# A change to a kernel

A Trainium2 kernel in raw Bass. Each change is traced through the code before it is run; then its result is given, and at the end why.

## The inputs

From the reference program:

~~~python
kernel_name = 'mk_adaln_d1_jaxref_r8_0735a8'
_drawn_inputs = setup_inputs
def setup_inputs(seed: int=0):
    np.random.seed(seed)
    _w = jnp.asarray
    def _L0_attn_setup():
        import jax, jax.numpy as jnp
        import numpy as np
        B, T, D = (4, 512, 128)
        def _ssm(v, A, C):
            decay = jax.nn.sigmoid(A)
            vT = jnp.swapaxes(v, 0, 1)
            def step(h, vt):
                h = decay * h + vt
                return (h, h)
            h0 = jnp.zeros(vT.shape[1:], dtype=v.dtype)
            _, hs = jax.lax.scan(step, h0, vT)
            return jnp.swapaxes(hs, 0, 1) * C
        key = jax.random.key(seed)
        ks = jax.random.split(key, 7)
        s_in = 1.0 / np.sqrt(D)
        return {'x': jax.random.normal(ks[0], (B, T, D), dtype=jnp.float32), 'W_in': jax.random.uniform(ks[1], (D, 2 * D), jnp.float32, -s_in, s_in), 'b_in': jax.random.uniform(ks[2], (2 * D,), jnp.float32, -s_in, s_in), 'A': jax.random.normal(ks[3], (D,), dtype=jnp.float32), 'C': jax.random.normal(ks[4], (D,), dtype=jnp.float32), 'W_out': jax.random.uniform(ks[5], (D, D), jnp.float32, -s_in, s_in), 'b_out': jax.random.uniform(ks[6], (D,), jnp.float32, -s_in, s_in)}
    _L0_attn_in = _L0_attn_setup()
    def _L0_ffn_setup():
        import jax, jax.numpy as jnp
        import numpy as np
        THRESHOLD = 0.1
        key = jax.random.key(seed)
        k1, k2, k3 = jax.random.split(key, 3)
        B, S, D, E = (4, 512, 128, 8)
        inputs = jax.random.normal(k1, (B, S, D), dtype=jnp.float32)
        gate_w = jax.random.normal(k2, (D, E), dtype=jnp.float32) * 0.02
        gate_b = jnp.zeros((E,), dtype=jnp.float32)
        expert_w = jax.random.normal(k3, (E, D, D), dtype=jnp.float32) * 0.02
        expert_b = jnp.zeros((E, D), dtype=jnp.float32)
        return {'inputs': inputs, 'gate_w': gate_w, 'gate_b': gate_b, 'expert_w': expert_w, 'expert_b': expert_b}
    _L0_ffn_in = _L0_ffn_setup()
    _L0_c = _w((lambda *s: np.random.randn(*s).astype(np.float32) * 0.05)(8, 128))
    _L0_wmod = _w((lambda *s: np.random.randn(*s).astype(np.float32) * 0.05)(128, 6 * 128) * 128 ** (-0.5))
    _d = {'L0_attn_x': _L0_attn_in['x'], 'L0_attn_W_in': _L0_attn_in['W_in'], 'L0_attn_b_in': _L0_attn_in['b_in'], 'L0_attn_A': _L0_attn_in['A'], 'L0_attn_C': _L0_attn_in['C'], 'L0_attn_W_out': _L0_attn_in['W_out'], 'L0_attn_b_out': _L0_attn_in['b_out'], 'L0_ffn_gate_w': _L0_ffn_in['gate_w'], 'L0_ffn_gate_b': _L0_ffn_in['gate_b'], 'L0_ffn_expert_w': _L0_ffn_in['expert_w'], 'L0_ffn_expert_b': _L0_ffn_in['expert_b'], 'L0_c': _L0_c, 'L0_wmod': _L0_wmod}
    _x0 = _d['L0_attn_x']
    _d['L0_attn_x'] = jax.random.normal(jax.random.fold_in(jax.random.key(seed), 1), (8, 1024, 128), dtype=_x0.dtype)
    del _x0
    return _d
def setup_inputs(seed=0):
    import zlib
    import numpy as np
    out = dict(_drawn_inputs(seed))
    spreads = {'L0_ffn_gate_b': (0.0, 0.8), 'L0_ffn_expert_b': (0.0, 0.777)}
    factors = {'L0_attn_b_in': 3.692, 'L0_attn_b_out': 4.289, 'L0_ffn_gate_w': 4.616}
    for name, (base, spread) in spreads.items():
        noise = np.random.default_rng([zlib.crc32(name.encode()), seed]).standard_normal(out[name].shape)
        drawn = base * np.exp(spread * noise) if base else spread * noise
        out[name] = jnp.asarray(drawn.astype(out[name].dtype))
    for name, factor in factors.items():
        out[name] = (out[name] * factor).astype(out[name].dtype)
    return out
~~~

## The kernel

This version passes the check below. Parts that the changes do not touch are left out, as marked.

~~~python
# ... lines 1 to 10 stand in the diff
P = 128
TILES = 4
GROUP = TILES * P
# ... lines 14 to 20 stand in the diff
DVE_HALF = 7
PART = 32
def adaln_kernel(nc, x_d, w_in_d, b_in_d, a_d, c_skip_d, w_out_d, b_out_d, gate_w_d, gate_b_d,
                 expert_w_d, expert_b_d, cond_d, wmod_d, out_d):
    batches, seq, d = x_d.shape
    experts = gate_w_d.shape[1]
    groups = batches * seq // GROUP
    per_batch = seq // GROUP
    assert d == P and experts == 8 and per_batch == 2 and groups % SLOTS == 0
    TE = TILES * experts
    first_looped, looped = 1, groups - SLOTS
    x_g = x_d.rearrange("b t d -> (b t) d").rearrange("(g j p) d -> g p j d", j=TILES, p=P)
    out_g = out_d.rearrange("b t d -> (b t) d").rearrange("(g j p) d -> g p j d", j=TILES, p=P)
    with ExitStack() as ctx:
        def sb(name, shape, dt=F32):
            return ctx.enter_context(nc.sbuf_tensor(name, shape, dt))
        def bank(name):
            return ctx.enter_context(nc.psum_tensor(name, [P, 512], F32))
        def sem(name):
            return ctx.enter_context(nc.semaphore(name))
        ident = sb("ident", [P, P])
        w_in = sb("w_in", [P, 2 * P])
        wmod = sb("wmod", [P, 6 * P])
        w_out = sb("w_out", [P, P])
# ... lines 45 to 51 stand in the diff
        expert_b = sb("expert_b", [3 * TE, TILES * P])
        expert_b_parts = sb("expert_b_parts", [3 * TE, TILES * P], F32R)
        cond = sb("cond", [batches, P])
        cond_tanh = sb("cond_tanh", [batches, P])
# ... lines 56 to 63 left out
        decay = sb("decay", [P, 1])
# ... lines 65 to 71 left out
        b_v_parts = sb("b_v_parts", [3 * PART, P], BF16)
        ones_bf = sb("ones_bf", [3 * PART, GROUP], BF16)
        gab_parts = sb("gab_parts", [3 * PART, P], BF16)
        pick_bf = sb("pick_bf", [3 * PART, batches, P], BF16)
# ... lines 76 to 80 left out
        x_in = sb("x_in", [P, SLOTS, GROUP])
        x1 = sb("x1", [P, SLOTS, GROUP])
        xn1 = sb("xn1", [P, 2, GROUP])
        xn2 = sb("xn2", [P, 2, GROUP])
        h1_t = sb("h1_t", [P, 2, GROUP])
        h2_t = sb("h2_t", [P, 2, GROUP])
        h2_hi = sb("h2_hi", [P, 2, GROUP], F32R)
        h2_lo = sb("h2_lo", [P, 2, GROUP], F32R)
        hs = sb("hs", [P, 2, GROUP])
        gate_th = sb("gate_th", [P, 2, GROUP])
# ... lines 91 to 104 stand in the diff
        l_sum = sb("l_sum", [P, TILES])
        keep = sb("keep", [P, TILES, experts])
        w_sum = sb("w_sum", [P, TILES])
        w_inv = sb("w_inv", [P, TILES])
        w_kept = sb("w_kept", [P, TILES, experts])
        wts = sb("wts", [P, 2, TILES, experts])
        w_parts = sb("w_parts", [P, 3, TE], F32R)
        w_parts_t = sb("w_parts_t", [3 * TE, 2, P], F32R)
        z = sb("z", [P, 2, TILES, experts, P])
        mix = sb("mix", [P, 2, TILES, P])
        mix_g = sb("mix_g", [P, 2, TILES, P])
        ring = [bank(f"ring{r}") for r in range(RING)]
        bank_a = bank("bank_a")
        bank_b = bank("bank_b")
        bank_v = bank("bank_v")
# ... lines 120 to 122 left out
        late_in = sem("late_in")
# ... lines 124 to 130 left out
        hi_ready = sem("hi_ready")
        gb_ready = sem("gb_ready")
        picks_ready = sem("picks_ready")
        silu2_ready = sem("silu2_ready")
# ... lines 135 to 140 stand in the diff
        silu_t_done = sem("silu_t_done")
        mod_done = sem("mod_done")
        ga_done = sem("ga_done")
# ... lines 144 to 150 stand in the diff
        xn1_ready = sem("xn1_ready")
        xn2_ready = sem("xn2_ready")
        xt_ready = sem("xt_ready")
        h1_ready = sem("h1_ready")
        v_ready = sem("v_ready")
        g_ready = sem("g_ready")
        scan_done = sem("scan_done")
        gate_done = sem("gate_done")
        y_ready = sem("y_ready")
        o_ready = sem("o_ready")
        x1_ready = sem("x1_ready")
        x1t_ready = sem("x1t_ready")
# ... lines 163 to 173 stand in the diff
        bias_ready = sem("bias_ready")
# ... lines 175 to 181 stand in the diff
        out_ready = sem("out_ready")
        out_sent = sem("out_sent")
        x1_free = sem("x1_free")
        block = ctx.enter_context(nc.Block())
        def steps(eng, step, first, last):
            for s in range(first, first_looped):
                step(s, 0)
            with eng.Fori(0, looped // SLOTS) as i:
                for s in range(first_looped, first_looped + SLOTS):
                    step(s, i)
            for s in range(first_looped + looped, last + 1):
                step(s, 0)
        def wait_apart(eng, *waits):
            waits = [(semaphore, v if isinstance(v, int) else eng.to_reg(v)) for semaphore, v in waits]
            eng.wait_ge(ident_ready, 1)
            for semaphore, value in waits:
                eng.wait_ge(semaphore, value)
# ... lines 199 to 202 left out
        def slot_of(buf, g):
            if isinstance(g, int):
                return by_tile(buf[:, g % SLOTS, :])
            return buf[:, bass.ds(g % SLOTS, 1), :].rearrange("p s (j n) -> p (s j) n", j=TILES)
        @block.sync
        def _(sp):
            def arrived(g):
                sp.wait_ge(x_loaded, 16 * (g + 1))
                sp.sem_inc(x_ready, 1)
            def load(g):
                sp.dma_start(slot_of(x_in, g), x_g[g]).then_inc(x_loaded, 16)
            def refill(g):
                arrived(g + SLOTS - 1)
                wait_apart(sp, (x1_ready, g + 1))
                sp.dma_start(slot_of(x_in, g), x_g[g + SLOTS]).then_inc(x_loaded, 16)
            def store(g):
                wait_apart(sp, (out_ready, g + 1))
                sp.dma_start(out_g[g], slot_of(x1, g)).then_inc(out_sent, 16)
                sp.wait_ge(out_sent, 16 * (g + 1))
                sp.sem_inc(x1_free, 1)
            load(0)
            sp.sem_inc(x1_free, SLOTS)
            sp.dma_start(cond[:, :], cond_d).then_inc(cond_in, 16)
            sp.dma_start(wmod[:, :], wmod_d).then_inc(cond_in, 16)
            sp.dma_start(w_in[:, :], w_in_d).then_inc(early_in, 16)
            for g in range(1, SLOTS):
                arrived(g - 1)
                load(g)
            head = 3
            for g in range(head):
                refill(g)
            with sp.Fori(0, groups - SLOTS - head) as g:
# ... lines 235 to 241 stand in the diff
        @block.gpsimd
        def _(pool):
            nc.gpsimd.memset(ident[:, :], 0.0).then_inc(ident_zero, 1)
            nc.gpsimd.memset(expert_b[:, :], 0.0).then_inc(zeroed, 1)
            pool.wait_ge(ident_zero, 1)
            nc.gpsimd.affine_select(out=ident[:, :], in_=ident[:, :], compare_op=ALU.not_equal,
                                    fill=1.0, base=0, pattern=[[-1, P]],
# ... lines 249 to 262 stand in the diff
                    pool.wait_ge(e_used[k % RING], 2 * g + k // RING + 1 + 2 * q)
                nc.gpsimd.tensor_tensor(z[:, g % 2, t, 0:4, :], z[:, g % 2, t, 0:4, :],
                                        z[:, g % 2, t, 4:8, :], ALU.add).then_inc(pair_added, 1)
            def step(s, i):
                q = SLOTS * i
                g1, g0, gt = s + 1, s, s - 1
                E, T = 0 <= g0 < groups, 0 <= gt < groups
                if g1 >= 2:
                    if g1 < groups:
                        wait_apart(pool, (rstd_ready, g1 + 3 + q), (x1t_ready, g1 - 1 + q))
                else:
                    pool.wait_ge(rstd_ready, g1 + 3)
                if 0 <= g1 < groups:
                    norm(x1, g1 % SLOTS, xn2, g1, 0).then_inc(xn2_ready, 1)
                if 0 <= g1 + 2 < groups:
                    if g1 >= 0:
                        wait_apart(pool, (xt_ready, g1 + 1 + q))
                    norm(x_in, (g1 + 2) % SLOTS, xn1, g1, TILES).then_inc(xn1_ready, 1)
                if E:
                    fold(g0, 0, q)
                    fold(g0, 1, q)
                if T:
                    wait_apart(pool, (mix_ready, gt + 1 + q))
                    if gt == 0:
                        pool.wait_ge(gb_ready, 1)
                    b = gt // per_batch + (SLOTS // per_batch) * i
                    nc.gpsimd.tensor_tensor(
                        mix_g[:, gt % 2], mix[:, gt % 2],
                        gb_all[:, bass.ds(b, 1), :].to_broadcast([P, TILES, P]),
                        ALU.mult).then_inc(mixg_ready, 1)
                if E:
                    pool.wait_ge(pair_added, 4 * g0 + 2 + 4 * q)
                    nc.gpsimd.tensor_tensor(z[:, g0 % 2, 0:2, 0:2, :], z[:, g0 % 2, 0:2, 0:2, :],
                                            z[:, g0 % 2, 0:2, 2:4, :], ALU.add).then_inc(pair_added, 1)
                    fold(g0, 2, q)
                if s == -3:
                    pool.wait_ge(hi_ready, 1)
                    nc.gpsimd.tensor_tensor(expert_w_lo[:, :], expert_w[:, :],
                                            expert_w_hi[:, :].bitcast(F32),
                                            ALU.subtract).then_inc(lo_ready, 1)
            steps(pool, step, -3, groups)
        @block.scalar
        def _(act):
            def column(v):
                return v.rearrange("(p o) -> p o", o=1)
            def row(v):
                return v.rearrange("(o n) -> o n", o=1)
            act.dma_start(a_col[:, :], column(a_d)).then_inc(early_in, 16)
            act.dma_start(b_gate[:, :], column(b_in_d[P:2 * P])).then_inc(early_in, 16)
            act.dma_start(c_col[:, :], column(c_skip_d)).then_inc(early_in, 16)
            act.dma_start(b_v_row[:, :], row(b_in_d[0:P])).then_inc(early_in, 16)
# ... lines 314 to 320 stand in the diff
                    expert_w_d[4 * h:4 * h + 4].rearrange("e d n -> d e n")).then_inc(late_in, 16)
            act.wait_ge(cond_in, 32)
            act.wait_ge(early_in, 16 * 6)
            nc.scalar.activation(cond_tanh[:, :], cond[:, :], ACT.Tanh, scale=0.5)
# ... lines 325 to 330 left out
            for part in range(3):
                for t in range(TILES):
                    r = part * TE + t * experts
                    act.dma_start(expert_b[r:r + experts, t * P:(t + 1) * P], expert_b_d).then_inc(bias_in, 16)
            def late_prep():
                act.wait_ge(late_in, 16 * 5)
# ... lines 337 to 340 left out
                for h in range(2):
                    last = nc.scalar.copy(gb_all[:, 4 * h:4 * h + 4, :],
                                          ring[2 + h][:, :].rearrange("p (b n) -> p b n", b=4))
                last.then_inc(gb_ready, 1)
            def mod(k, b):
                return mod_cols[:, k, bass.ds(b, 1)]
            def weigh(g0, k, q):
                r, t, h = k % RING, k // 2, k % 2
                act.wait_ge(e_ready[r], 2 * g0 + k // RING + 1 + 2 * q)
                for e in range(4 * h, 4 * h + 4):
                    last = nc.scalar.activation(
                        z[:, g0 % 2, t, e, :], ring[r][:, (e % 4) * P:(e % 4 + 1) * P], ACT.Copy,
                        scale=wts[:, g0 % 2, t, e:e + 1])
                last.then_inc(e_used[r], 1)
            def step(s, i):
                q = SLOTS * i
                g2, g1, g0, gt = s + 2, s + 1, s, s - 1
                bq = (SLOTS // per_batch) * i
                A, B, E, T = 0 <= g2 < groups, 0 <= g1 < groups, 0 <= g0 < groups, 0 <= gt < groups
                if s == -2:
                    late_prep()
                if T:
                    weigh(gt, 6, q)
                if A:
# ... lines 365 to 367 left out
                    nc.scalar.activation(gate_th[:, g2 % 2, :], bank_g[:, :], ACT.Tanh,
                                         bias=b_gate_half[:, 0:1], scale=0.5).then_inc(gate_done, 1)
# ... lines 370 to 374 left out
                if B:
                    if g1 >= 2:
                        wait_apart(act, (x1t_ready, g1 + 1 + q), (h2_split, g1 - 1 + q),
                                   (e_ready[RING - 1], 2 * g1 - 2 + 2 * q))
                    else:
                        act.wait_ge(x1t_ready, g1 + 1)
                    b = g1 // per_batch + bq
                    nc.scalar.activation(h2_t[:, g1 % 2, :], bank_b[:, :], ACT.Identity,
                                         bias=mod(2, b), scale=mod(3, b))
                    nc.scalar.activation(h2_hi[:, g1 % 2, :], bank_b[:, :], ACT.Identity,
# ... lines 385 to 389 left out
                if 0 <= g2 + 1 < groups:
# ... lines 391 to 396 left out
                    b = (g2 + 1) // per_batch + bq
                    nc.scalar.activation(h1_t[:, (g2 + 1) % 2, :], bank_a[:, :], ACT.Identity,
                                         bias=mod(0, b), scale=mod(1, b)).then_inc(h1_ready, 1)
                if E:
                    act.wait_ge(wt_ready, g0 + 1 + q)
                    nc.scalar.copy(w_parts_t[:, g0 % 2, :], bank_g[0:3 * TE, 0:P]).then_inc(wt_copied, 1)
                if B:
                    act.wait_ge(sub_ready, g1 + 1 + q)
                    nc.scalar.activation(l_exp[:, :, :], l_sub[:, :, :], ACT.Exp).then_inc(exp_ready, 1)
            steps(act, step, -3, groups)
        @block.vector
        def _(dve):
            vec = nc.vector
            made = [0]
            def prep(ins):
                made[0] += 1
                ins.then_inc(prep_step, 1)
                dve.wait_ge(prep_step, made[0])
            def split_rows(src, rest, mid, dst, n):
                prep(vec.tensor_copy(dst[0:n, :], src))
                prep(vec.tensor_tensor(rest, src, dst[0:n, :], ALU.subtract))
                prep(vec.tensor_copy(dst[PART:PART + n, :], rest))
                prep(vec.tensor_copy(mid, dst[PART:PART + n, :]))
                prep(vec.tensor_tensor(rest, rest, mid, ALU.subtract))
                return vec.tensor_copy(dst[2 * PART:2 * PART + n, :], rest)
            def picks():
                one_hot = ident[0:batches, 0:batches].unsqueeze(2).to_broadcast([batches, batches, P])
# ... lines 424 to 426 left out
                for part in range(3):
                    last = vec.tensor_copy(pick_bf[PART * part:PART * part + batches, :, :], one_hot)
                last.then_inc(picks_ready, 1)
            def modulation():
                dve.wait_ge(mod_done, 1)
                for k, plus in ((0, 0.0), (1, 1.0), (2, 0.0), (3, 1.0)):
                    last = vec.tensor_scalar(mod_cols[:, k, :], bank_b[:, k * batches:(k + 1) * batches],
                                             plus, None, ALU.add)
                last.then_inc(mod_ready, 1)
                dve.wait_ge(mod_done, 2)
                rows = bank_v[0:batches, 0:2 * P]
                prep(vec.tensor_scalar(g_sign[:, :], rows, 0.0, 2.0, ALU.is_ge, ALU.mult))
                prep(vec.tensor_scalar(g_sign[:, :], g_sign[:, :], -1.0, None, ALU.add))
                prep(vec.tensor_tensor(g_abs[:, :], g_sign[:, :], rows, ALU.mult))
                vec.scalar_tensor_tensor(out=g_rows[:, :], in0=g_abs[:, :], scalar=GATE_FLOOR,
                                         in1=g_sign[:, :], op0=ALU.max, op1=ALU.mult).then_inc(guarded, 1)
            def v_bias():
                prep(vec.tensor_scalar(decay[:, :], a_tanh[:, :], 0.5, 0.5, ALU.mult, ALU.add))
                split_rows(b_v_row[:, :], res_row[:, :], res_row_mid[:, :], b_v_parts, 1) \
# ... lines 446 to 451 stand in the diff
                    vec.tensor_tensor(w_outg[:, 4 * h:4 * h + 4, :],
                                      ring[h][:, :].rearrange("p (b n) -> p b n", b=4),
                                      w_outc[:, :].unsqueeze(1).to_broadcast([P, 4, P]), ALU.mult)
                prep(vec.tensor_tensor(res_rows[:, :], g_rows[:, 0:P], b_out_row[:, :], ALU.mult))
                split_rows(res_rows[:, :], res_rows[:, :], res_rows_mid[:, :], gab_parts, batches) \
                    .then_inc(outw_ready, 1)
            def bias_parts():
                dve.wait_ge(hi_ready, 2)
                low = slice(2 * TE, 3 * TE)
                vec.tensor_tensor(expert_b_parts[low, :], expert_b[low, :],
                                  expert_b_parts[low, :].bitcast(F32), ALU.subtract) \
# ... lines 463 to 469 stand in the diff
                    dve.wait_ge(root_step, ROOT * (pair + 2) + n + ROOT * q)
# ... lines 471 to 588 stand in the diff
                    bias_parts()
                if A:
                    dve.wait_ge(o_ready, g2 + 1 + q)
                    dve.wait_ge(x1_free, g2 + 1 + q)
                    vec.tensor_tensor(x1[:, g2 % SLOTS, :], bank_a[:, :], x_in[:, g2 % SLOTS, :],
                                      ALU.add).then_inc(x1_ready, 1)
# ... lines 595 to 608 stand in the diff
                        root(n, g2, q)
                    if n == 0 and T:
                        dve.wait_ge(pair_added, 4 * gt + 4 + 4 * q)
                        dve.wait_ge(e_used[3], 2 * gt + 2 + 2 * q)
# ... lines 613 to 655 stand in the diff
        @block.tensor
        def _(pe):
            mm = nc.tensor.matmul
            pe.wait_ge(ident_ready, 1)
# ... lines 660 to 664 left out
            for k, section in enumerate((0, 1, 3, 4)):
                last = mm(bank_b[:, k * batches:(k + 1) * batches],
                          wmod[:, section * P:(section + 1) * P], silu_t[:, :], start=True, stop=True)
            last.then_inc(mod_done, 1)
            for k, section in enumerate((2, 5)):
                last = mm(bank_v[0:batches, k * P:(k + 1) * P], silu_t[:, :],
                          wmod[:, section * P:(section + 1) * P], start=True, stop=True)
            last.then_inc(mod_done, 1)
            def gate_rows():
                pe.wait_ge(picks_ready, 1)
                pe.wait_ge(guarded, 1)
                for k, done in ((0, ga_done), (1, gb_done)):
                    for b in range(batches):
                        last = mm(ring[2 * k + b // 4][:, (b % 4) * P:(b % 4 + 1) * P], pick[:, b, :],
                                  g_rows[:, k * P:(k + 1) * P], start=True, stop=True)
                    last.then_inc(done, 1)
            def turn(bank_x, src, par, done):
                for j in range(TILES):
                    last = nc.tensor.transpose(bank_x[:, j * P:(j + 1) * P], tile(src, par, j), ident[:, :])
                last.then_inc(done, 1)
            def half(k, g0, q):
                r, t, h = k % RING, k // 2, k % 2
                if g0 >= 1 or k >= RING:
                    pe.wait_ge(e_used[r], 2 * g0 + k // RING + 2 * q)
                cols = slice(4 * h * P, (4 * h + 4) * P)
                hi, lo = tile(h2_hi, g0 % 2, t), tile(h2_lo, g0 % 2, t)
                mm(ring[r][:, :], hi, expert_w_hi[:, cols], start=True, stop=False)
                mm(ring[r][:, :], hi, expert_w_lo[:, cols], start=False, stop=False)
                mm(ring[r][:, :], lo, expert_w_hi[:, cols], start=False, stop=True).then_inc(e_ready[r], 1)
            def step(s, i):
                q = SLOTS * i
                g2, g1, g0, gt = s + 2, s + 1, s, s - 1
                bq = (SLOTS // per_batch) * i
                A, B, E, T = 0 <= g2 < groups, 0 <= g1 < groups, 0 <= g0 < groups, 0 <= gt < groups
# ... lines 699 to 706 left out
                if A:
# ... lines 708 to 711 left out
                    elif not E:
                        pe.wait_ge(scan_done, g2)
                    mm(bank_v[:, :], b_v_parts[:, :], ones_bf[:, :], start=True, stop=False)
                    mm(bank_v[:, :], w_in[:, 0:P], h1_t[:, g2 % 2, :], start=False,
                       stop=True).then_inc(v_ready, 1)
                    if g0 >= 1:
                        pe.wait_ge(wt_copied, g0 + q)
                    mm(bank_g[:, :], w_in[:, P:2 * P], h1_t[:, g2 % 2, :], start=True,
# ... lines 720 to 724 left out
                if T:
                    pe.wait_ge(wt_copied, gt + 1 + q)
                    if gt == 0:
                        pe.wait_ge(bias_parts_ready, 1)
                    if A:
                        pe.wait_ge(scan_done, g2 + 1 + q)
                    else:
                        pe.wait_ge(mix_ready, gt)
                    mm(bank_v[:, :], w_parts_t[:, gt % 2, :], expert_b_parts[:, :], start=True,
                       stop=True).then_inc(bias_ready, 1)
                if A:
# ... lines 736 to 738 left out
                    b = g2 // per_batch + bq
                    mm(bank_a[:, :], pick_bf[:, bass.ds(b, 1), :].rearrange("p b n -> p (b n)"),
                       gab_parts[:, :].unsqueeze(1).to_broadcast([3 * PART, TILES, P]),
                       start=True, stop=False)
                    for j in range(TILES):
                        last = mm(bank_a[:, j * P:(j + 1) * P], tile(y_t, g2 % 2, j),
                                  w_outg[:, bass.ds(b, 1), :].rearrange("p b n -> p (b n)"),
                                  start=False, stop=(j == TILES - 1))
                    last.then_inc(o_ready, 1)
# ... lines 748 to 763 stand in the diff
                    if g2 >= 0:
                        pe.wait_ge(x1_ready, g2 + 1 + q)
                    turn(bank_a, xn1, (g2 + 1) % 2, xt_ready)
                if E:
                    half(5, g0, q)
                    pe.wait_ge(wp_ready, g0 + 1 + q)
                    pe.wait_ge(gate_done, min(g2 + 1, groups) + q)
                    nc.tensor.transpose(bank_g[0:3 * TE, 0:P],
# ... lines 772 to 775 left out
            steps(pe, step, -3, groups)
# ... lines 777 to 797 left out
~~~

## The check

Each version is built for the chip and then run in the instruction-level simulator with its race detector on. The run must end, and the outputs must be finite and agree with the reference within bounds. A version can fail by a data race, a semaphore race, a deadlock, NaN or inf, wrong values, a read of memory that it has not written, or a refusal by the build. The simulator fills memory that was never written with NaN and refuses most reads of bytes that still belong to an earlier tile.

## Change 1, to the kernel above

~~~diff
--- before.py
+++ after.py
@@ -1,10 +1,10 @@
 from contextlib import ExitStack
 import concourse.bass as bass
 from concourse import mybir
+I32 = mybir.dt.int32
 F32 = mybir.dt.float32
 F32R = mybir.dt.float32r
 BF16 = mybir.dt.bfloat16
-I32 = mybir.dt.int32
 ALU = mybir.AluOpType
 ACT = mybir.ActivationFunctionType
 AX = mybir.AxisListType
@@ -14,7 +14,9 @@
 LN_EPS = 1e-5
 THRESHOLD = 0.1
 GATE_FLOOR = 0.25
-RSQRT_SEED = float(0x5F3759DF)
+RSQRT_SEED = float(0x5F1FFFF9)
+RSQRT_C, RSQRT_D = 0.703952253, 2.38924456
+LAST_SCALE = 0.375
 SLOTS = 4
 RING = 4
 HALVES = 8
@@ -45,7 +47,10 @@
         w_outc = sb("w_outc", [P, P])
         w_outg = sb("w_outg", [P, batches, P])
         gate_w = sb("gate_w", [P, experts])
-        gate_b = sb("gate_b", [P, experts])
+        gate_b = sb("gate_b", [1, TE])
+        gate_b_rest = sb("gate_b_rest", [1, TE])
+        gate_b_mid = sb("gate_b_mid", [1, TE])
+        gate_b_parts = sb("gate_b_parts", [3 * PART, TE], BF16)
         expert_w = sb("expert_w", [P, experts * P])
         expert_w_hi = sb("expert_w_hi", [P, experts * P], F32R)
         expert_w_lo = sb("expert_w_lo", [P, experts * P], F32R)
@@ -91,14 +96,12 @@
         y_t = sb("y_t", [P, 2, GROUP])
         bn1 = sb("bn1", [P, TILES, 6])
         bn2 = sb("bn2", [P, TILES, 6])
-        mean_var = sb("mean_var", [P, 2 * TILES, 2])
+        mean_var = sb("mean_var", [P, 2, 2 * TILES, 2])
         var_e = sb("var_e", [P, 2 * TILES])
         half_bits = sb("half_bits", [P, 2 * TILES], I32)
         guess = sb("guess", [P, 2 * TILES])
         guess_t = sb("guess_t", [P, 2 * TILES])
         rstd = sb("rstd", [P, 2, 2 * TILES])
-        neg_mean = sb("neg_mean", [P, 2, 2 * TILES])
-        logit = sb("logit", [P, TILES, experts])
         l_max = sb("l_max", [P, TILES])
         l_sub = sb("l_sub", [P, TILES, experts])
         l_exp = sb("l_exp", [P, TILES, experts])
@@ -135,6 +138,7 @@
         mod_ready = sem("mod_ready")
         guarded = sem("guarded")
         v_bias_ready = sem("v_bias_ready")
+        gate_b_ready = sem("gate_b_ready")
         outw_ready = sem("outw_ready")
         bias_parts_ready = sem("bias_parts_ready")
         prep_step = sem("prep_step")
@@ -144,7 +148,8 @@
         gb_done = sem("gb_done")
         x_loaded = sem("x_loaded")
         x_ready = sem("x_ready")
-        bn_done = sem("bn_done")
+        bn1_done = sem("bn1_done")
+        bn2_done = sem("bn2_done")
         stats_done = sem("stats_done")
         root_step = sem("root_step")
         rstd_ready = sem("rstd_ready")
@@ -163,11 +168,11 @@
         h2_ready = sem("h2_ready")
         h2_split = sem("h2_split")
         logit_ready = sem("logit_ready")
-        logit_read = sem("logit_read")
         router_step = sem("router_step")
         sub_ready = sem("sub_ready")
         exp_ready = sem("exp_ready")
         w_ready = sem("w_ready")
+        hi_part_ready = sem("hi_part_ready")
         wp_ready = sem("wp_ready")
         wt_ready = sem("wt_ready")
         wt_copied = sem("wt_copied")
@@ -175,7 +180,6 @@
         e_ready = [sem(f"e_ready{r}") for r in range(RING)]
         e_used = [sem(f"e_used{r}") for r in range(RING)]
         pair_added = sem("pair_added")
-        chain_step = sem("chain_step")
         mix_step = sem("mix_step")
         mix_ready = sem("mix_ready")
         mixg_ready = sem("mixg_ready")
@@ -235,7 +239,7 @@
                 store(g)
                 refill(g + head)
             arrived(groups - 1)
-            sp.sem_inc(x_ready, 1)
+            sp.sem_inc(x_ready, 2)
             with sp.Fori(groups - SLOTS - head, groups) as g:
                 store(g)
             sp.wait_ge(out_sent, 16 * groups)
@@ -249,14 +253,15 @@
                                     channel_multiplier=1).then_inc(ident_ready, 1)
             nc.gpsimd.memset(b_v_parts[:, :], 0.0)
             nc.gpsimd.memset(gab_parts[:, :], 0.0)
+            nc.gpsimd.memset(gate_b_parts[:, :], 0.0)
             nc.gpsimd.memset(ones_bf[:, :], 1.0)
             nc.gpsimd.memset(pick_bf[:, :, :], 0.0).then_inc(zeroed, 1)
             def norm(src, slot_src, dst, pair, col):
                 for j in range(TILES):
                     last = nc.gpsimd.tensor_scalar(
                         tile(dst, pair % 2, j), tile(src, slot_src, j),
-                        neg_mean[:, pair % 2, col + j:col + j + 1],
-                        rstd[:, pair % 2, col + j:col + j + 1], ALU.add, ALU.mult)
+                        mean_var[:, pair % 2, col + j, 0:1],
+                        rstd[:, pair % 2, col + j:col + j + 1], ALU.subtract, ALU.mult)
                 return last
             def fold(g, t, q):
                 for k in (2 * t, 2 * t + 1):
@@ -314,7 +319,8 @@
             act.dma_start(b_out_row[:, :], row(b_out_d).to_broadcast([batches, P])).then_inc(early_in, 16)
             act.dma_start(w_out[:, :], w_out_d).then_inc(late_in, 16)
             act.dma_start(gate_w[:, :], gate_w_d).then_inc(late_in, 16)
-            act.dma_start(gate_b[:, :], row(gate_b_d).to_broadcast([P, experts])).then_inc(late_in, 16)
+            act.dma_start(gate_b[:, :].rearrange("o (j e) -> o j e", j=TILES),
+                          row(gate_b_d).unsqueeze(1).to_broadcast([1, TILES, experts])).then_inc(late_in, 16)
             for h in range(2):
                 act.dma_start(
                     expert_w[:, h * 512:(h + 1) * 512].rearrange("p (e n) -> p e n", e=4),
@@ -446,6 +452,8 @@
                     .then_inc(v_bias_ready, 1)
             def out_weights():
                 dve.wait_ge(late_in, 16 * 5)
+                split_rows(gate_b[:, :], gate_b_rest[:, :], gate_b_mid[:, :], gate_b_parts, 1) \
+                    .then_inc(gate_b_ready, 1)
                 prep(vec.tensor_scalar(w_outc[:, :], w_out[:, :], c_half[:, 0:1], None, ALU.mult))
                 dve.wait_ge(ga_done, 1)
                 for h in range(2):
@@ -463,7 +471,7 @@
                     .then_inc(bias_parts_ready, 1)
             def stats(buf, g, bn, j):
                 return vec.bn_stats(bn[:, j, :], tile(buf, g % SLOTS, j))
-            ROOT = 11
+            ROOT = 9
             def root(n, pair, q):
                 par = pair % 2
                 if n:
@@ -471,118 +479,119 @@
                 else:
                     dve.wait_ge(stats_done, pair + 3 + q)
                 if n == 0:
-                    vec.tensor_scalar(neg_mean[:, par, :], mean_var[:, :, 0], -1.0, None, ALU.mult)
-                    ins = vec.tensor_scalar(var_e[:, :], mean_var[:, :, 1], LN_EPS, None, ALU.add)
+                    ins = vec.tensor_scalar(var_e[:, :], mean_var[:, par, :, 1], LN_EPS, None, ALU.add)
                 elif n == 1:
                     ins = vec.tensor_scalar(half_bits[:, :], var_e[:, :].bitcast(I32), 1, None,
                                             ALU.logical_shift_right)
                 elif n == 2:
                     ins = vec.tensor_scalar(guess[:, :].bitcast(I32), half_bits[:, :], -1.0, RSQRT_SEED,
                                             ALU.mult, ALU.add)
-                elif n % 3 == 0:
-                    ins = vec.scalar_tensor_tensor(out=guess_t[:, :], in0=guess[:, :], scalar=-0.5,
-                                                   in1=guess[:, :], op0=ALU.mult, op1=ALU.mult)
-                elif n % 3 == 1:
+                elif n == 3:
+                    ins = vec.scalar_tensor_tensor(out=guess_t[:, :], in0=guess[:, :],
+                                                   scalar=-LAST_SCALE * RSQRT_C, in1=guess[:, :],
+                                                   op0=ALU.mult, op1=ALU.mult)
+                elif n == 5:
+                    ins = vec.scalar_tensor_tensor(out=guess[:, :], in0=guess_t[:, :],
+                                                   scalar=LAST_SCALE * RSQRT_C * RSQRT_D, in1=guess[:, :],
+                                                   op0=ALU.add, op1=ALU.mult)
+                elif n == 6:
+                    ins = vec.scalar_tensor_tensor(out=guess_t[:, :], in0=guess[:, :],
+                                                   scalar=LAST_SCALE ** -2, in1=guess[:, :],
+                                                   op0=ALU.mult, op1=ALU.mult)
+                elif n in (4, 7):
                     ins = vec.tensor_tensor(guess_t[:, :], guess_t[:, :], var_e[:, :], ALU.mult)
+                elif n == 8:
+                    ins = vec.scalar_tensor_tensor(out=guess_t[:, :], in0=guess_t[:, :], scalar=-10.0 / 3.0,
+                                                   in1=guess_t[:, :], op0=ALU.add, op1=ALU.mult)
                 else:
-                    dst = rstd[:, par, :] if n == ROOT else guess[:, :]
-                    ins = vec.scalar_tensor_tensor(out=dst, in0=guess_t[:, :], scalar=1.5,
+                    ins = vec.scalar_tensor_tensor(out=rstd[:, par, :], in0=guess_t[:, :], scalar=5.0,
                                                    in1=guess[:, :], op0=ALU.add, op1=ALU.mult)
                 ins.then_inc(rstd_ready if n == ROOT else root_step, 1)
-            ROUTER, ROUTER_ALL = 7, 11
+            ROUTER, ROUTER_ALL = 6, 10
             def router(n, g, q):
                 def before(k):
                     dve.wait_ge(router_step, ROUTER * g + k + ROUTER * q)
                 spread = [P, TILES, experts]
+                logit = bank_b[:, 0:TE].rearrange("p (j e) -> p j e", j=TILES)
                 if n == 0:
                     dve.wait_ge(logit_ready, g + 1 + q)
-                    vec.tensor_tensor(logit[:, :, :],
-                                      bank_b[:, 0:TE].rearrange("p (j e) -> p j e", j=TILES),
-                                      gate_b[:, :].unsqueeze(1).to_broadcast(spread),
-                                      ALU.add).then_inc(logit_read, 1)
+                    vec.tensor_reduce(l_max[:, :], logit, AX.X, ALU.max).then_inc(router_step, 1)
                 elif n == 1:
-                    dve.wait_ge(logit_read, g + 1 + q)
-                    vec.tensor_reduce(l_max[:, :], logit[:, :, :], AX.X, ALU.max).then_inc(router_step, 1)
-                elif n == 2:
                     before(1)
-                    vec.tensor_tensor(l_sub[:, :, :], logit[:, :, :],
+                    vec.tensor_tensor(l_sub[:, :, :], logit,
                                       l_max[:, :].unsqueeze(2).to_broadcast(spread),
                                       ALU.subtract).then_inc(sub_ready, 1)
-                elif n == 3:
+                elif n == 2:
                     dve.wait_ge(exp_ready, g + 1 + q)
                     vec.tensor_reduce(l_sum[:, :], l_exp[:, :, :], AX.X, ALU.add).then_inc(router_step, 1)
-                elif n == 4:
+                elif n == 3:
                     before(2)
                     vec.scalar_tensor_tensor(out=keep[:, :, :], in0=l_sum[:, :].unsqueeze(2).to_broadcast(spread),
                                              scalar=THRESHOLD, in1=l_exp[:, :, :],
                                              op0=ALU.mult, op1=ALU.is_le).then_inc(router_step, 1)
-                elif n == 5:
+                elif n == 4:
                     before(3)
                     vec.tensor_tensor(w_kept[:, :, :], keep[:, :, :], l_exp[:, :, :],
                                       ALU.mult).then_inc(router_step, 1)
-                elif n == 6:
+                elif n == 5:
                     before(4)
                     vec.tensor_reduce(w_sum[:, :], w_kept[:, :, :], AX.X, ALU.add).then_inc(router_step, 1)
-                elif n == 7:
+                elif n == 6:
                     before(5)
                     vec.reciprocal(w_inv[:, :], w_sum[:, :]).then_inc(router_step, 1)
-                elif n == 8:
+                elif n == 7:
                     before(6)
                     if g >= 2:
                         dve.wait_ge(e_used[2], 2 * g - 2 + 2 * q)
                     vec.tensor_tensor(wts[:, g % 2], w_kept[:, :, :],
                                       w_inv[:, :].unsqueeze(2).to_broadcast(spread),
                                       ALU.mult).then_inc(w_ready, 1)
-                elif n == 9:
+                elif n == 8:
                     dve.wait_ge(w_ready, g + 1 + q)
                     if g >= 1:
                         dve.wait_ge(wt_ready, g + q)
                     vec.tensor_copy(w_parts[:, 0:3:2, :],
                                     wts[:, g % 2].rearrange("p j e -> p (j e)").unsqueeze(1)
-                                    .to_broadcast([P, 2, TE])).then_inc(router_step, 1)
+                                    .to_broadcast([P, 2, TE])).then_inc(hi_part_ready, 1)
                 else:
-                    before(7)
+                    dve.wait_ge(hi_part_ready, g + 1 + q)
                     vec.tensor_tensor(w_parts[:, 1, :], wts[:, g % 2].rearrange("p j e -> p (j e)"),
                                       w_parts[:, 0, :].bitcast(F32), ALU.subtract).then_inc(wp_ready, 1)
-            def chain(n, g, q):
+            def weigh_last(n, g, q):
                 if n == 0:
                     dve.wait_ge(e_ready[3], 2 * g + 2 + 2 * q)
                     dve.wait_ge(e_used[2], 2 * g + 2 + 2 * q)
-                else:
-                    dve.wait_ge(chain_step, 3 * g + n + 3 * q)
                 ins = vec.scalar_tensor_tensor(
-                    out=z[:, g % 2, 3, 0, :], in0=ring[3][:, n * P:(n + 1) * P],
-                    scalar=wts[:, g % 2, 3, 4 + n:5 + n], in1=z[:, g % 2, 3, 0, :],
+                    out=z[:, g % 2, 3, n, :], in0=ring[3][:, n * P:(n + 1) * P],
+                    scalar=wts[:, g % 2, 3, 4 + n:5 + n], in1=z[:, g % 2, 3, n, :],
                     op0=ALU.mult, op1=ALU.add)
-                ins.then_inc(e_used[3] if n == 3 else chain_step, 1)
+                if n == 3:
+                    ins.then_inc(e_used[3], 1)
             def step(s, i):
                 q = SLOTS * i
                 g2, g1, gt = s + 2, s + 1, s - 1
                 A, B, T = 0 <= g2 < groups, 0 <= g1 < groups, 0 <= gt < groups
                 next_norm = 0 <= g2 + 2 < groups
-                if T:
-                    chain(0, gt, q)
+                more_x = 0 <= g2 + 3 < groups
+                def x_stats(j):
+                    if more_x:
+                        if j == 0:
+                            dve.wait_ge(x_ready, g2 + 4 + q)
+                        ins = stats(x_in, g2 + 3, bn1, j)
+                        if j == TILES - 1:
+                            ins.then_inc(bn1_done, 1)
                 if A:
+                    dve.wait_ge(gate_done, g2 + 1 + q)
                     dve.wait_ge(scan_done, g2 + 1 + q)
-                    dve.wait_ge(gate_done, g2 + 1 + q)
                     vec.scalar_tensor_tensor(out=y_t[:, g2 % 2, :], in0=gate_th[:, g2 % 2, :], scalar=1.0,
                                              in1=hs[:, g2 % 2, :], op0=ALU.add,
                                              op1=ALU.mult).then_inc(y_ready, 1)
                 if T:
-                    chain(1, gt, q)
+                    for n in range(4):
+                        weigh_last(n, gt, q)
                     dve.wait_ge(pair_added, 4 * gt + 3 + 4 * q)
                     vec.tensor_tensor(mix[:, gt % 2, 0:2, :], z[:, gt % 2, 0:2, 0, :],
                                       z[:, gt % 2, 0:2, 1, :], ALU.add)
-                    chain(2, gt, q)
-                if next_norm:
-                    dve.wait_ge(x_ready, g2 + 3 + q)
-                    for j in range(2):
-                        last = stats(x_in, g2 + 2, bn1, j)
-                if T:
-                    chain(3, gt, q)
-                if next_norm:
-                    for j in range(2, TILES):
-                        last = stats(x_in, g2 + 2, bn1, j)
                 if g2 == 0:
                     out_weights()
                 if g1 == 0:
@@ -595,14 +604,17 @@
                     dve.wait_ge(x1_ready, g2 + 1 + q)
                     for j in range(TILES):
                         last = stats(x1, g2, bn2, j)
+                    last.then_inc(bn2_done, 1)
                 if A or next_norm:
-                    last.then_inc(bn_done, 1)
-                    wait_apart(dve, (bn_done, g2 + 3 + q))
+                    if A:
+                        wait_apart(dve, (bn2_done, g2 + 1 + q))
+                    else:
+                        dve.wait_ge(bn1_done, g2 + 3)
                     for j in range(TILES):
                         if A:
-                            last = vec.bn_aggr(mean_var[:, j, :], bn2[:, j, :])
+                            last = vec.bn_aggr(mean_var[:, g2 % 2, j, :], bn2[:, j, :])
                         if next_norm:
-                            last = vec.bn_aggr(mean_var[:, TILES + j, :], bn1[:, j, :])
+                            last = vec.bn_aggr(mean_var[:, g2 % 2, TILES + j, :], bn1[:, j, :])
                     last.then_inc(stats_done, 1)
                 for n in range(ROOT + 1):
                     if A or next_norm:
@@ -613,43 +625,50 @@
                         vec.tensor_reduce(mix[:, gt % 2, 2:4, :],
                                           z[:, gt % 2, 2:4, 0:4, :].rearrange("p t e n -> p t n e"),
                                           AX.X, ALU.add).then_inc(mix_step, 1)
-                    if n == 1 and T:
+                    if n == 1:
+                        x_stats(0)
+                    if n == 2 and T:
                         dve.wait_ge(bias_ready, gt + 1 + q)
                         dve.wait_ge(mix_step, gt + 1 + q)
                         vec.tensor_tensor(mix[:, gt % 2], mix[:, gt % 2], by_tile(bank_v[:, :]),
                                           ALU.add).then_inc(mix_ready, 1)
-                    if n == 2 and B:
+                    if n == 3:
+                        x_stats(1)
+                    if n == 4 and B:
                         dve.wait_ge(h2_ready, g1 + 1 + q)
                         vec.tensor_tensor(h2_lo[:, g1 % 2, :], h2_t[:, g1 % 2, :],
                                           h2_hi[:, g1 % 2, :].bitcast(F32),
                                           ALU.subtract).then_inc(h2_split, 1)
-                    if 3 <= n < 6 and B:
-                        router(n - 3, g1, q)
-                    if n == 6 and 0 <= g2 + 1 < groups:
-                        if g2 + 1 == 0:
-                            v_bias()
-                        dve.wait_ge(v_ready, g2 + 2 + q)
-                        if (g2 + 1) % per_batch:
-                            dve.wait_ge(scan_done, g2 + 1 + q)
-                        vec.tensor_tensor_scan(
-                            hs[:, (g2 + 1) % 2, :], decay[:, 0:1].to_broadcast([P, GROUP]), bank_v[:, :],
-                            hs[:, g2 % 2, GROUP - 1:GROUP] if (g2 + 1) % per_batch else 0.0,
-                            ALU.mult, ALU.add).then_inc(scan_done, 1)
-                    if n >= 7 and B:
-                        router(n - 4, g1, q)
-                    if n == 9 and T:
+                    if n == 5:
+                        x_stats(2)
+                    if n >= 6 and n < 8 and B:
+                        router(n - 6, g1, q)
+                    if n == 8:
+                        x_stats(3)
+                if 0 <= g2 + 1 < groups:
+                    if g2 + 1 == 0:
+                        v_bias()
+                    dve.wait_ge(v_ready, g2 + 2 + q)
+                    if (g2 + 1) % per_batch:
+                        dve.wait_ge(scan_done, g2 + 1 + q)
+                    vec.tensor_tensor_scan(
+                        hs[:, (g2 + 1) % 2, :], decay[:, 0:1].to_broadcast([P, GROUP]), bank_v[:, :],
+                        hs[:, g2 % 2, GROUP - 1:GROUP] if (g2 + 1) % per_batch else 0.0,
+                        ALU.mult, ALU.add).then_inc(scan_done, 1)
+                for n in range(2, ROUTER_ALL):
+                    if B:
+                        router(n, g1, q)
+                    if n == 3 and T:
                         dve.wait_ge(mixg_ready, gt + 1 + q)
                         vec.tensor_tensor(x1[:, gt % SLOTS, :],
                                           mix_g[:, gt % 2].rearrange("p j n -> p (j n)"),
                                           x1[:, gt % SLOTS, :], ALU.add).then_inc(out_ready, 1)
-                if B:
-                    for n in range(ROOT - 3, ROUTER_ALL):
-                        router(n, g1, q)
-            vec.memset(mean_var[:, :, :], 1.0)
+            vec.memset(mean_var[:, :, :, :], 1.0)
             picks()
             dve.wait_ge(tanh_ready, 1)
             vec.scalar_tensor_tensor(out=cond_silu2[:, :], in0=cond_tanh[:, :], scalar=1.0,
                                      in1=cond[:, :], op0=ALU.add, op1=ALU.mult).then_inc(silu2_ready, 1)
+            step(-5, 0)
             step(-4, 0)
             modulation()
             steps(dve, step, -3, groups)
@@ -748,16 +767,19 @@
                 if B:
                     pe.wait_ge(xn2_ready, g1 + 1 + q)
                     if g1 >= 1:
-                        pe.wait_ge(logit_read, g1 + q)
+                        pe.wait_ge(sub_ready, g1 + q)
                     turn(bank_b, xn2, g1 % 2, x1t_ready)
                 if E:
                     half(3, g0, q)
                     half(4, g0, q)
                 if B:
                     pe.wait_ge(h2_ready, g1 + 1 + q)
+                    if g1 == 0:
+                        pe.wait_ge(gate_b_ready, 1)
+                    mm(bank_b[:, 0:TE], ones_bf[:, 0:P], gate_b_parts[:, :], start=True, stop=False)
                     for j in range(TILES):
                         last = mm(bank_b[:, j * experts:(j + 1) * experts], tile(h2_t, g1 % 2, j),
-                                  gate_w[:, :], start=True, stop=True)
+                                  gate_w[:, :], start=False, stop=(j == TILES - 1))
                     last.then_inc(logit_ready, 1)
                 if 0 <= g2 + 1 < groups:
                     pe.wait_ge(xn1_ready, g2 + 2 + q)
~~~

### Trace

1. Hunks in order.
   - Imports: I32 moves.
   - Constants: new RSQRT_SEED, RSQRT_C, RSQRT_D, LAST_SCALE.
   - Buffers: gate_b becomes [1, TE] with rest, mid and bf16 parts. mean_var gains a parity dimension. neg_mean and logit go.
   - Semaphores: gate_b_ready, bn1_done, bn2_done and hi_part_ready are added. bn_done, logit_read and chain_step go.
   - SP: the final `sem_inc(x_ready, ...)` rises from 1 to 2.
   - Pool: memset of gate_b_parts; norm reads mean_var and subtracts.
   - ACT: the gate_b load has a new shape.
   - DVE: gate_b split, ROOT 9, router with 10 stages on bank_b, weigh_last in place of chain, x stats one group further ahead and spread among the root stages, scan after the root loop, extra step(-5, 0).
   - PE: waits on sub_ready, and a bias matmul opens the logit group in bank_b.

2. Root arithmetic. With y the seed and v the variance, n = 3, 4, 5 give 0.375·C·y·(D − v·y²), which is 0.375·y1. Stage 6 multiplies by 0.375⁻² and squares, giving y1². Stage 7 gives a = v·y1², stage 8 gives a² − 10a/3, and stage 9 gives (a² − 10a/3 + 5)·0.375·y1 = y1·(15 − 10a + 3a²)/8. That is a valid third-order step. Stage numbers 0..9 match ROOT = 9, with nine root_step increments per pair.

3. Is mean_var overwritten while Pool still reads it? Pair p is read by the norms behind `rstd_ready, g1 + 3`. The same parity is rewritten for pair p+2, after DVE has waited `o_ready` for group p+2. That output needs xn1 of group p+2, which Pool writes in its norm with pair p, the later of the two norms. The write is ordered.

4. Gate bias. late_in still gets five loads (w_out, gate_w, gate_b, two expert_w halves), so 80 matches `16 * 5`. split_rows fills rows 0, 32 and 64; the other rows come from the new memset, placed before the last `zeroed` increment. The wait on zeroed lies in omitted lines. `ones_bf[:, 0:P]` is [96, 128] and gate_b_parts is [96, 32], so out is [128, 32]. The first matmul has start=True and covers all 32 columns; the four that follow accumulate where the bits are set. The Trainium skill's PSUM page states exactly that behaviour.

5. bank_b reuse. router(0) reads it, then router(1) reads it and increments sub_ready. PE waits `sub_ready, g1` before turning the next group in. DVE is strict FIFO, so the later completion covers the earlier read. ACT reads bank_b for h2 before h2_ready, which PE awaits before the bias matmul; the increment itself is on an omitted line.

6. weigh_last writes four distinct slots z[..., 3, 0:4], and the tensor_reduce over e 0:4 waits `e_used[3] >= 2gt+2`. The first half of tile 3 is guarded by `e_used[2] >= 2g+2`. The removed chain_step waits guarded one accumulator that no longer exists. Router counts: stages 0, 2, 3, 4, 5 and 6 increment router_step, six per group, so ROUTER = 6 holds; stage 8 moved to hi_part_ready.

7. x_ready totals. groups = 8·1024/512 = 16. The arrived calls for 0..15 give 16, and the last increment makes 18. In the runtime loop, real g2 reaches 14, and `g2 + 4 + q` asks for 18. The total suffices; the two surplus trips read old data from slots 0 and 1, which nobody refills. Does each count also come early enough?

8. SP by hand. `arrived(g - 1)` for g = 1..3 gives x_ready 3. `refill(0)` does arrived(3), refill(1) arrived(4), refill(2) arrived(5): x_ready is 6. Refills 0, 1 and 2 then wait x1_ready 1, 2 and 3 before issuing loads 4, 5 and 6. The loop's first trip runs `store(g)` with g = 0, then `refill(g + head)` = refill(3), whose first act is arrived(6), making x_ready 7. Store(0) first waits `out_ready >= 1`.

9. DVE by hand.
   - step(-5): g2 = -3, x stats of group 0, wait x_ready 1.
   - step(-4): bn1_done ≥ 1 holds, stats of group 1, wait 2.
   - step(-3): wait 3. step(-2): wait 4. step(-1), g2 = 1: wait 5. step(0), g2 = 2: wait 6, met by arrived(5) in refill(2), which needs only x1_ready 2 from the step before.
   - step(1), the first looped step with i = 0: g2 = 3, gt = 0. After x1 of group 3 and root(1), `x_stats(0)` executes `dve.wait_ge(x_ready, g2 + 4 + q)`, which is 7.

10. Who supplies 7? Only arrived(6), behind store(0), behind out_ready 1. The only out_ready increment is the x1 add under `if n == 3 and T` in the second loop. T first holds at s = 1, and that add stands after the root loop, the scan and router stages 2 and 3 of the same step. DVE cannot reach it while parked at x_stats(0). SP cannot pass store(0). Could other lines raise x_ready? The final total of 18 equals the greatest wait, and the increment of 2 comes only after the SP loop. No printed engine other than SP touches it.

11. The former code waited `x_ready, g2 + 3`. At s = 1 that is 6, already given by refill(2) before store(0). The lookahead grew by one group while `head = 3` stayed, so the cycle is new. Data for group 6 may already be in SBUF, since load 6 needed only x1_ready 3; the announcement alone is stuck.

12. Could the early steps fail otherwise? bn1 is rewritten in x_stats after the aggregates, with root(0) waiting stats_done between them. In A steps the aggregate waits only bn2_done, whose instruction follows the bn1 stats in the strict FIFO. The scan moved later waits v_ready, which PE's next step makes after bank_v's readers; mix_ready comes at n = 2, before it. gate_b_ready comes in step -2, before PE's g1 = 0. None of these stops the run earlier on the printed lines.

13. Weighing. The cycle DVE x_ready 7 → SP store(0) out_ready 1 → DVE step 1's later add occurs on every schedule, before the first output is stored. The lesser doubt is ordering carried by bn2_done alone for bn1. The forecast is a deadlock at the first looped step.

Verdict before the run: it deadlocks (chance of passing: 3 in 100).

### Result

The version deadlocked.

~~~text
DeadlockException: Deadlock detected!
simulate(): machine quiescent with 11 timeline(s) still parked — deadlock:
  Core 0: DVE waits for SP, SP waits for DVE.
  The program has branches, so an instruction said to be still to come may never run.
  Core 0: DVE is stuck at I-1400 (BNStats, kernel.py:473): x_ready (Sem126) is 6 and must be >= 7. SP I-112 (EventSemaphore) would add 1, but comes 5 instructions after I-2693, where SP is stuck; 2 more instructions would add to it.
  Core 0: SP is stuck at I-2693 (FusedRegOps, just before kernel.py:224): out_ready (Sem168) is 0 and must be >= 1. DVE I-1464 (TensorTensor, kernel.py:663) would add 1, but comes 33 instructions after I-1400, where DVE is stuck; 7 more instructions would add to it.
  Core 0: PE is stuck at I-2274 (EventSemaphore, just before kernel.py:733): h2_split (Sem145) is 2 and must be >= 3. DVE I-1422 (TensorTensor, kernel.py:639) would add 1, but comes 12 instructions after I-1400, whe
~~~

## Trying a fix

Steps 8 to 11 found this cycle: BNStats I-1400 has x_ready 6 and needs 7, while SP waits for out_ready 1, now 0. The repair is to announce group 6 before store(0). Raising head to 4 does so and keeps the longer lookahead in later trips.

~~~diff
--- before.py
+++ after.py
@@ -233,5 +233,5 @@
                 arrived(g - 1)
                 load(g)
-            head = 3
+            head = 4
             for g in range(head):
                 refill(g)
~~~

Refill(3) now raises x_ready to 7 before store(0); its x1_ready 4 precedes the parked stats. Later, step s needs refill(s + 2), behind store(s - 2), whose output belongs to step s - 1. Its x1_free arrives likewise in time. The SP loops become 8 and 8 stores, with 12 refills and x_ready still 18. The remaining risk is a race or value error hidden in later looped steps or omitted lines. Chance of passing: 90 in 100.

The patched version passed the check.

The run bears out the cause. The patch cures it: group 6 is announced before `store(0)`, and the lookahead stays. `store(g)` now follows the wait for `x1_ready` g + 4, which DVE raises earlier in the step that raises `out_ready` to g + 1, so that wait closes no new cycle. Calling `refill(g + head)` before `store(g)` in the loop would serve too. The patched version was not run on a chip.

## Why change 1 failed

Both engines run in order, so an increment placed behind a wait cannot serve that wait; this comes from the code. Before the change the wait at s = 1 was `x_ready, g2 + 3`, and the announcements ahead of the first store met it. A chip would hang too (not run).

The trace in hindsight. The forecast was right. Steps 8 to 10 decided it, and they hold.

The total of 18 in step 7 recounts, with g2 = 13 and 14 as the surplus trips, and the patched version keeps it. Step 4 left the wait on `zeroed` open, step 5 the `h2_ready` increment, and step 12 passed over omitted PE lines before the v matmul. The patched version has all three unchanged and passed the simulator, so none of them trips the check.

To carry over. When a change reads inputs further ahead, recount how many arrivals the loading engine announces before each of its waits on that reader's output. A total that matches at the end does not show that each count comes in time.
